# Completion tracking for the per-tile stores of the layer-1 attention output into the DRAM scratch used for the head shuffle

A Trainium2 kernel in raw Bass, reviewed for correctness before it was run.

## The reference

~~~python
import numpy as np
import jax
import jax.numpy as jnp
def _softmax(x, axis=-1):
    return jax.nn.softmax(x, axis=axis)
def _gelu(x):
    return jax.nn.gelu(x, approximate=True)
def _silu(x):
    return jax.nn.silu(x)
def _sigmoid(x):
    return jax.nn.sigmoid(x)
def _layernorm(x, axis=-1, eps=1e-05):
    m = jnp.mean(x, axis=axis, keepdims=True)
    v = jnp.var(x, axis=axis, keepdims=True)
    return (x - m) / jnp.sqrt(v + eps)
def _scatter_add(tgt, idx, src, axis=0):
    return tgt.at[idx].add(src)
def _segment_sum(src, seg, n):
    return jax.ops.segment_sum(src, seg, n)
kernel_name = 'mk_adaln_d2_jaxref_r8_6b6791'
def setup_inputs(seed: int=0):
    np.random.seed(seed)
    _w = jnp.asarray
    def _L0_attn_setup():
        import jax, jax.numpy as jnp
        import numpy as np
        import math
        B, T, E = (2, 256, 256)
        G, QPG, D = (4, 4, 128)
        def sinusoidal_pe(t, d, dtype):
            pos = jnp.arange(t, dtype=jnp.float32)[:, None]
            i = jnp.arange(0, d, 2, dtype=jnp.float32)
            inv_freq = jnp.exp(-(jnp.log(10000.0) * i / d))
            ang = pos * inv_freq
            pe = jnp.zeros((t, d), dtype=jnp.float32)
            pe = pe.at[:, 0::2].set(jnp.sin(ang)).at[:, 1::2].set(jnp.cos(ang))
            return pe.astype(dtype)
        key = jax.random.key(seed)
        ks = jax.random.split(key, 6)
        s = lambda fan_in: 1.0 / math.sqrt(fan_in)
        return {'x': jax.random.normal(ks[0], (B, T, E), dtype=jnp.float32), 'wq': jax.random.uniform(ks[1], (E, G * QPG * D), jnp.float32, -s(E), s(E)), 'bq': jax.random.uniform(ks[2], (G * QPG * D,), jnp.float32, -s(E), s(E)), 'wkv': jax.random.uniform(ks[3], (E, 2 * G * D), jnp.float32, -s(E), s(E)), 'bkv': jax.random.uniform(ks[4], (2 * G * D,), jnp.float32, -s(E), s(E)), 'wo': jax.random.uniform(ks[5], (G * QPG * D, E), jnp.float32, -s(G * QPG * D), s(G * QPG * D))}
    _L0_attn_in = _L0_attn_setup()
    def _L0_ffn_setup():
        import jax, jax.numpy as jnp
        import numpy as np
        H = 256
        I = 128
        K = 8
        E = 128
        TOPK = 4
        EPS = 1e-08
        key = jax.random.key(seed)
        ks = jax.random.split(key, 10)
        s = 0.02
        return {'x': jax.random.normal(ks[0], (4, 256, H), jnp.float32), 'w_router': jax.random.normal(ks[1], (H, E), jnp.float32) * s, 'w_gate': jax.random.normal(ks[2], (H, K * I), jnp.float32) * s, 'w_up': jax.random.normal(ks[3], (H, K * I), jnp.float32) * s, 'w_down': jax.random.normal(ks[4], (I, H), jnp.float32) * s, 'amplitudes': jax.random.normal(ks[5], (E, K, 2), jnp.float32) * 0.1, 'expert_scale': jnp.ones((E,), jnp.float32), 'shared_w_gate': jax.random.normal(ks[6], (H, 2 * I), jnp.float32) * s, 'shared_w_up': jax.random.normal(ks[7], (H, 2 * I), jnp.float32) * s, 'shared_w_down': jax.random.normal(ks[8], (2 * I, H), jnp.float32) * s}
    _L0_ffn_in = _L0_ffn_setup()
    _L0_c = _w((lambda *s: np.random.randn(*s).astype(np.float32) * 0.05)(1, 256))
    _L0_wmod = _w((lambda *s: np.random.randn(*s).astype(np.float32) * 0.05)(256, 6 * 256) * 256 ** (-0.5))
    def _L1_attn_setup():
        import jax, jax.numpy as jnp
        import numpy as np
        N_EMBD = 256
        N_HEADS = 16
        HEAD_DIM = N_EMBD // N_HEADS
        THETA = 10000.0
        def _rope_tables(seq_len, head_dim):
            inv = 1.0 / THETA ** (jnp.arange(0, head_dim, 2, dtype=jnp.float32) / head_dim)
            pos = jnp.arange(seq_len, dtype=jnp.float32)
            freqs = jnp.outer(pos, inv)
            return (jnp.cos(freqs)[None, :, None, :], jnp.sin(freqs)[None, :, None, :])
        def _apply_rope(t, cos, sin):
            B, S, H, D = t.shape
            tr = t.reshape(B, S, H, D // 2, 2)
            x0, x1 = (tr[..., 0], tr[..., 1])
            r0 = x0 * cos - x1 * sin
            r1 = x0 * sin + x1 * cos
            return jnp.stack([r0, r1], axis=-1).reshape(B, S, H, D)
        key = jax.random.key(seed)
        ks = jax.random.split(key, 9)
        B, S, E = (4, 256, N_EMBD)
        scale = 1.0 / np.sqrt(E)
        inp = {'x': jax.random.normal(ks[0], (B, S, E), dtype=jnp.float32), 'Wq': jax.random.normal(ks[1], (E, E), dtype=jnp.float32) * scale, 'bq': jnp.zeros((E,), dtype=jnp.float32), 'Wk': jax.random.normal(ks[2], (E, E), dtype=jnp.float32) * scale, 'bk': jnp.zeros((E,), dtype=jnp.float32), 'Wv': jax.random.normal(ks[3], (E, E), dtype=jnp.float32) * scale, 'bv': jnp.zeros((E,), dtype=jnp.float32), 'Wo': jax.random.normal(ks[4], (E, E), dtype=jnp.float32) * scale, 'bo': jnp.zeros((E,), dtype=jnp.float32)}
        return inp
    _L1_attn_in = _L1_attn_setup()
    def _L1_ffn_setup():
        import jax, jax.numpy as jnp
        import numpy as np
        B, S, DIM = (2, 256, 256)
        INTER = 176
        E = 8
        K = 2
        SHARED = 1
        ROUTE_SCALE = 1.0
        def _expert(xt, w1, w2, w3, cw=None):
            h = jax.nn.silu((xt @ w1.T).astype(jnp.float32)) * (xt @ w3.T).astype(jnp.float32)
            if cw is not None:
                h = cw[:, None] * h
            return h.astype(xt.dtype) @ w2.T
        key = jax.random.key(seed)
        ks = jax.random.split(key, 9)
        bf = lambda k, shape: (jax.random.normal(k, shape, dtype=jnp.float32) * 0.02).astype(jnp.bfloat16)
        return {'x': jax.random.normal(ks[0], (B, S, DIM), dtype=jnp.float32).astype(jnp.bfloat16), 'gate_w': jax.random.normal(ks[1], (E, DIM), dtype=jnp.float32) * 0.02, 'gate_b': jax.random.normal(ks[2], (E,), dtype=jnp.float32) * 0.01, 'w1': bf(ks[3], (E, INTER, DIM)), 'w2': bf(ks[4], (E, DIM, INTER)), 'w3': bf(ks[5], (E, INTER, DIM)), 'sw1': bf(ks[6], (SHARED * INTER, DIM)), 'sw2': bf(ks[7], (DIM, SHARED * INTER)), 'sw3': bf(ks[8], (SHARED * INTER, DIM))}
    _L1_ffn_in = _L1_ffn_setup()
    _L1_c = _w((lambda *s: np.random.randn(*s).astype(np.float32) * 0.05)(1, 256))
    _L1_wmod = _w((lambda *s: np.random.randn(*s).astype(np.float32) * 0.05)(256, 6 * 256) * 256 ** (-0.5))
    _d = {'L0_attn_x': _L0_attn_in['x'], 'L0_attn_wq': _L0_attn_in['wq'], 'L0_attn_bq': _L0_attn_in['bq'], 'L0_attn_wkv': _L0_attn_in['wkv'], 'L0_attn_bkv': _L0_attn_in['bkv'], 'L0_attn_wo': _L0_attn_in['wo'], 'L0_ffn_w_router': _L0_ffn_in['w_router'], 'L0_ffn_w_gate': _L0_ffn_in['w_gate'], 'L0_ffn_w_up': _L0_ffn_in['w_up'], 'L0_ffn_w_down': _L0_ffn_in['w_down'], 'L0_ffn_amplitudes': _L0_ffn_in['amplitudes'], 'L0_ffn_expert_scale': _L0_ffn_in['expert_scale'], 'L0_ffn_shared_w_gate': _L0_ffn_in['shared_w_gate'], 'L0_ffn_shared_w_up': _L0_ffn_in['shared_w_up'], 'L0_ffn_shared_w_down': _L0_ffn_in['shared_w_down'], 'L0_c': _L0_c, 'L0_wmod': _L0_wmod, 'L1_attn_Wq': _L1_attn_in['Wq'], 'L1_attn_bq': _L1_attn_in['bq'], 'L1_attn_Wk': _L1_attn_in['Wk'], 'L1_attn_bk': _L1_attn_in['bk'], 'L1_attn_Wv': _L1_attn_in['Wv'], 'L1_attn_bv': _L1_attn_in['bv'], 'L1_attn_Wo': _L1_attn_in['Wo'], 'L1_attn_bo': _L1_attn_in['bo'], 'L1_ffn_gate_w': _L1_ffn_in['gate_w'], 'L1_ffn_gate_b': _L1_ffn_in['gate_b'], 'L1_ffn_w1': _L1_ffn_in['w1'], 'L1_ffn_w2': _L1_ffn_in['w2'], 'L1_ffn_w3': _L1_ffn_in['w3'], 'L1_ffn_sw1': _L1_ffn_in['sw1'], 'L1_ffn_sw2': _L1_ffn_in['sw2'], 'L1_ffn_sw3': _L1_ffn_in['sw3'], 'L1_c': _L1_c, 'L1_wmod': _L1_wmod}
    _x0 = _d['L0_attn_x']
    _d['L0_attn_x'] = jax.random.normal(jax.random.fold_in(jax.random.key(seed), 1), (1, 1024, 256), dtype=_x0.dtype)
    del _x0
    return _d
def reference(L0_attn_x, L0_attn_wq, L0_attn_bq, L0_attn_wkv, L0_attn_bkv, L0_attn_wo, L0_ffn_w_router, L0_ffn_w_gate, L0_ffn_w_up, L0_ffn_w_down, L0_ffn_amplitudes, L0_ffn_expert_scale, L0_ffn_shared_w_gate, L0_ffn_shared_w_up, L0_ffn_shared_w_down, L0_c, L0_wmod, L1_attn_Wq, L1_attn_bq, L1_attn_Wk, L1_attn_bk, L1_attn_Wv, L1_attn_bv, L1_attn_Wo, L1_attn_bo, L1_ffn_gate_w, L1_ffn_gate_b, L1_ffn_w1, L1_ffn_w2, L1_ffn_w3, L1_ffn_sw1, L1_ffn_sw2, L1_ffn_sw3, L1_c, L1_wmod):
    def _L0_attn_ref(x, wq, bq, wkv, bkv, wo):
        import jax, jax.numpy as jnp
        import numpy as np
        import math
        B, T, E = (2, 256, 256)
        G, QPG, D = (4, 4, 128)
        def sinusoidal_pe(t, d, dtype):
            pos = jnp.arange(t, dtype=jnp.float32)[:, None]
            i = jnp.arange(0, d, 2, dtype=jnp.float32)
            inv_freq = jnp.exp(-(jnp.log(10000.0) * i / d))
            ang = pos * inv_freq
            pe = jnp.zeros((t, d), dtype=jnp.float32)
            pe = pe.at[:, 0::2].set(jnp.sin(ang)).at[:, 1::2].set(jnp.cos(ang))
            return pe.astype(dtype)
        b, t, e = x.shape
        q = (x @ wq + bq).reshape(b, t, G, QPG, D).transpose(0, 2, 3, 1, 4)
        kv = (x @ wkv + bkv).reshape(b, t, G, 1, 2 * D).transpose(0, 2, 3, 1, 4)
        k, v = (kv[..., :D], kv[..., D:])
        pe = sinusoidal_pe(t, D, x.dtype)
        q = q + pe
        k = k + pe
        scores = jnp.einsum('bgqtd,bgksd->bgqts', q, k) / math.sqrt(D)
        causal = jnp.tril(jnp.ones((t, t), dtype=bool))
        scores = jnp.where(causal, scores, -jnp.inf)
        probs = jax.nn.softmax(scores, axis=-1)
        out = jnp.einsum('bgqts,bgksd->btgqd', probs, v).reshape(b, t, G * QPG * D)
        return out @ wo
    def _L0_ffn_ref(x, w_router, w_gate, w_up, w_down, amplitudes, expert_scale, shared_w_gate, shared_w_up, shared_w_down):
        import jax, jax.numpy as jnp
        import numpy as np
        H = 256
        I = 128
        K = 8
        E = 128
        TOPK = 4
        EPS = 1e-08
        B, S, _ = x.shape
        T = B * S
        xt = x.reshape(T, H)
        probs = jax.nn.softmax(xt @ w_router, axis=-1)
        topk_p, topk_idx = jax.lax.top_k(probs, TOPK)
        topk_w = topk_p / (jnp.sum(topk_p, axis=-1, keepdims=True) + EPS)
        gate = (xt @ w_gate).reshape(T, K, I)
        up = (xt @ w_up).reshape(T, K, I)
        basis = jax.nn.silu(gate) * up
        p = amplitudes[..., 0] ** 2 + amplitudes[..., 1] ** 2
        mix = p / (jnp.sum(p, axis=-1, keepdims=True) + EPS)
        mix_sel = mix[topk_idx]
        mixed = jnp.einsum('tek,tki->tei', mix_sel, basis)
        down = jnp.einsum('tei,ih->teh', mixed, w_down)
        coeff = topk_w * expert_scale[topk_idx]
        out = jnp.einsum('teh,te->th', down, coeff)
        shared = jax.nn.silu(xt @ shared_w_gate) * (xt @ shared_w_up) @ shared_w_down
        out = out + shared
        return out.reshape(B, S, H)
    def _L1_attn_ref(x, Wq, bq, Wk, bk, Wv, bv, Wo, bo):
        import jax, jax.numpy as jnp
        import numpy as np
        N_EMBD = 256
        N_HEADS = 16
        HEAD_DIM = N_EMBD // N_HEADS
        THETA = 10000.0
        def _rope_tables(seq_len, head_dim):
            inv = 1.0 / THETA ** (jnp.arange(0, head_dim, 2, dtype=jnp.float32) / head_dim)
            pos = jnp.arange(seq_len, dtype=jnp.float32)
            freqs = jnp.outer(pos, inv)
            return (jnp.cos(freqs)[None, :, None, :], jnp.sin(freqs)[None, :, None, :])
        def _apply_rope(t, cos, sin):
            B, S, H, D = t.shape
            tr = t.reshape(B, S, H, D // 2, 2)
            x0, x1 = (tr[..., 0], tr[..., 1])
            r0 = x0 * cos - x1 * sin
            r1 = x0 * sin + x1 * cos
            return jnp.stack([r0, r1], axis=-1).reshape(B, S, H, D)
        B, S, E = x.shape
        H, D = (N_HEADS, HEAD_DIM)
        q = (x @ Wq.T + bq).reshape(B, S, H, D)
        k = (x @ Wk.T + bk).reshape(B, S, H, D)
        v = (x @ Wv.T + bv).reshape(B, S, H, D)
        cos, sin = _rope_tables(S, D)
        q = _apply_rope(q, cos, sin)
        k = _apply_rope(k, cos, sin)
        qk = jnp.einsum('bshd,bstd->bsht', q, k) / jnp.sqrt(jnp.float32(D))
        att = jax.nn.softmax(qk, axis=-1)
        out = jnp.einsum('bsht,bstd->bshd', att, v)
        out = jnp.swapaxes(out, 1, 2).reshape(B, S, E)
        return out @ Wo.T + bo
    def _L1_ffn_ref(x, gate_w, gate_b, w1, w2, w3, sw1, sw2, sw3):
        import jax, jax.numpy as jnp
        import numpy as np
        B, S, DIM = (2, 256, 256)
        INTER = 176
        E = 8
        K = 2
        SHARED = 1
        ROUTE_SCALE = 1.0
        def _expert(xt, w1, w2, w3, cw=None):
            h = jax.nn.silu((xt @ w1.T).astype(jnp.float32)) * (xt @ w3.T).astype(jnp.float32)
            if cw is not None:
                h = cw[:, None] * h
            return h.astype(xt.dtype) @ w2.T
        Bx, Sx, D = x.shape
        xt = x.reshape(-1, D)
        T = xt.shape[0]
        scores = xt.astype(jnp.float32) @ gate_w.T
        scores = jnp.sqrt(jax.nn.softplus(scores))
        biased = scores + gate_b
        _, idx = jax.lax.top_k(biased, K)
        weights = jnp.take_along_axis(scores, idx, axis=1) * ROUTE_SCALE
        cw = jnp.einsum('tk,tke->te', weights, jax.nn.one_hot(idx, E, dtype=jnp.float32))
        y = jnp.zeros((T, D), dtype=xt.dtype)
        for e in range(E):
            y = y + _expert(xt, w1[e], w2[e], w3[e], cw[:, e])
        z = _expert(xt, sw1, sw2, sw3)
        return (y + z).reshape(Bx, Sx, D)
    x = L0_attn_x
    mod = (_silu(L0_c) @ L0_wmod).reshape(L0_c.shape[0], 6, 1, -1)
    sa, ca, ga, sb, cb, gb = (mod[:, 0], mod[:, 1], mod[:, 2], mod[:, 3], mod[:, 4], mod[:, 5])
    ga = (2 * (ga >= 0) - 1) * jnp.maximum(jnp.abs(ga), 0.25)
    gb = (2 * (gb >= 0) - 1) * jnp.maximum(jnp.abs(gb), 0.25)
    h = _layernorm(x, axis=-1) * (1 + ca) + sa
    x = x + ga * _L0_attn_ref(h, L0_attn_wq, L0_attn_bq, L0_attn_wkv, L0_attn_bkv, L0_attn_wo)
    h = _layernorm(x, axis=-1) * (1 + cb) + sb
    x = x + gb * _L0_ffn_ref(h, L0_ffn_w_router, L0_ffn_w_gate, L0_ffn_w_up, L0_ffn_w_down, L0_ffn_amplitudes, L0_ffn_expert_scale, L0_ffn_shared_w_gate, L0_ffn_shared_w_up, L0_ffn_shared_w_down)
    mod = (_silu(L1_c) @ L1_wmod).reshape(L1_c.shape[0], 6, 1, -1)
    sa, ca, ga, sb, cb, gb = (mod[:, 0], mod[:, 1], mod[:, 2], mod[:, 3], mod[:, 4], mod[:, 5])
    ga = (2 * (ga >= 0) - 1) * jnp.maximum(jnp.abs(ga), 0.25)
    gb = (2 * (gb >= 0) - 1) * jnp.maximum(jnp.abs(gb), 0.25)
    h = _layernorm(x, axis=-1) * (1 + ca) + sa
    x = x + ga * _L1_attn_ref(h, L1_attn_Wq, L1_attn_bq, L1_attn_Wk, L1_attn_bk, L1_attn_Wv, L1_attn_bv, L1_attn_Wo, L1_attn_bo)
    h = _layernorm(x, axis=-1) * (1 + cb) + sb
    x = x + gb * _L1_ffn_ref(h, L1_ffn_gate_w, L1_ffn_gate_b, L1_ffn_w1, L1_ffn_w2, L1_ffn_w3, L1_ffn_sw1, L1_ffn_sw2, L1_ffn_sw3)
    return x
_drawn_inputs = setup_inputs
def setup_inputs(seed=0):
    import zlib
    import numpy as np
    out = dict(_drawn_inputs(seed))
    spreads = {'L0_ffn_expert_scale': (1.0, 0.6),
     'L1_attn_bq': (0.0, 0.8),
     'L1_attn_bk': (0.0, 0.8),
     'L1_attn_bv': (0.0, 0.696),
     'L1_attn_bo': (0.0, 0.333)}
    factors = {'L0_attn_wq': 8.0,
     'L0_attn_bq': 8.0,
     'L0_attn_wkv': 4.619,
     'L0_attn_bkv': 8.0,
     'L0_attn_wo': 4.227,
     'L0_ffn_w_router': 8.0,
     'L0_ffn_w_gate': 8.0,
     'L0_ffn_w_up': 8.0,
     'L0_ffn_w_down': 8.0,
     'L0_ffn_amplitudes': 8.0,
     'L0_ffn_shared_w_gate': 8.0,
     'L0_ffn_shared_w_up': 8.0,
     'L0_ffn_shared_w_down': 8.0,
     'L0_c': 3.87,
     'L0_wmod': 3.853,
     'L1_ffn_gate_w': 8.0,
     'L1_ffn_gate_b': 8.0,
     'L1_ffn_w1': 8.0,
     'L1_ffn_w2': 8.0,
     'L1_ffn_w3': 8.0,
     'L1_ffn_sw1': 8.0,
     'L1_ffn_sw2': 8.0,
     'L1_ffn_sw3': 8.0}
    for name, (base, spread) in spreads.items():
        noise = np.random.default_rng([zlib.crc32(name.encode()), seed]).standard_normal(out[name].shape)
        drawn = base * np.exp(spread * noise) if base else spread * noise
        out[name] = jnp.asarray(drawn.astype(out[name].dtype))
    for name, factor in factors.items():
        out[name] = (out[name] * factor).astype(out[name].dtype)
    return out
~~~

## The kernel before

This version failed with a semaphore race:

~~~text
SemaphoreRace: DVE (I-4212) waits for semaphore $197 shuffled >= 16, which can be met by SP (I-97) (incremented it to 16) and also by SP (I-99) (incremented it to 32): on hardware the wait may pass after either.
~~~

Parts that the change does not touch are left out, as marked.

~~~python
from contextlib import ExitStack
import concourse.bass as bass
from concourse import mybir
P = 128
F32 = mybir.dt.float32
BF16 = mybir.dt.bfloat16
U32 = mybir.dt.uint32
ALU = mybir.AluOpType
ACT = mybir.ActivationFunctionType
AX = mybir.AxisListType
LN_EPS = 1e-5
TOP_EPS = 1e-8
GATE_FLOOR = 0.25
def build_program(nc, d, out):
    S, E = d["x"].shape
    NT = S // P
    KE = E // P
    HQ = d["wq"].shape[1] // P
    NG = d["wkv"].shape[1] // (2 * P)
    QPG = HQ // NG
    NU = NT * HQ
    NGR = NT * NG
    NB = 8
    NX = d["wr"].shape[1]
    H1, D1 = 16, E // 16
    INTER, NE = 176, 8
    HID = INTER * (NE + 1)
    KH = -(-HID // P)
    SCALE0 = float(P) ** -0.5
    SCALE1 = float(D1) ** -0.5
    LAG = 3
    with ExitStack() as ctx:
        def sb(name, shape, dt=F32):
            return ctx.enter_context(nc.sbuf_tensor(name, shape, dt))
        def sem(name):
            return ctx.enter_context(nc.semaphore(name))
# ... lines 37 to 125 left out
        vb = slot(5, 6)[:, 1024:1536].rearrange("p (b n) -> p b n", b=2)
        ropeA = slot(6, 7)[:, 0:512]
        ropeB = slot(6, 7)[:, 512:1024]
        qkr = slot(6, 7)[:, 1024:2048].rearrange("p (b n) -> p b n", b=2)
        ssub = slot(7, 8)[:, 0:256]
        e1 = slot(7, 8)[:, 256:768].rearrange("p (b n) -> p b n", b=2)
        av = slot(7, 8)[:, 768:1280].rearrange("p (b n) -> p b n", b=2)
        avr = slot(7, 8)[:, 1280:1536]
        m1 = slot(7, 8)[:, 1536:1568].rearrange("p (b n) -> p b n", b=2)
        s1 = slot(7, 8)[:, 1568:1584]
        r1 = slot(7, 8)[:, 1584:1600]
        mixed_rows = pt_region[:, 0:NT * E].rearrange("p (t n) -> p t n", t=NT)
        aT = pt_region[:, 2048:2048 + 512].bitcast(BF16).rearrange("p (b w n) -> p b w n", b=2, w=2)
        ytmp = pt_region[:, 2560:2816]
        hc = slot(1, 3)[:, 0:2 * HID].rearrange("p (b n) -> p b n", b=2)
        hcT = slot(3, 5)[:, 0:2 * KH * P].bitcast(BF16).rearrange("p (b w n) -> p b w n", b=2, w=2)
        th1 = slot(5, 6)[:, 0:704].rearrange("p (b n) -> p b n", b=2)
        a1 = slot(5, 6)[:, 704:1408].rearrange("p (b n) -> p b n", b=2)
        cw = slot(6, 7)[:, 0:NT * NE].rearrange("p (t n) -> p t n", t=NT)
        g_s = slot(6, 7)[:, 256:320]
        g_a = slot(6, 7)[:, 320:384]
        g_b = slot(6, 7)[:, 384:448]
        g_c = slot(6, 7)[:, 448:512]
        g_m = slot(6, 7)[:, 512:576]
        g_x = slot(6, 7)[:, 576:640]
        g_i = slot(6, 7)[:, 640:704]
        g_u = slot(6, 7)[:, 704:768].bitcast(U32)
        g_r = slot(6, 7)[:, 768:832]
        psS = ctx.enter_context(nc.psum_tensor("psS", [P, 4, 512], F32))
        psT = ctx.enter_context(nc.psum_tensor("psT", [P, 2, 512], F32))
        psO = ctx.enter_context(nc.psum_tensor("psO", [P, 512], F32))
        psM = ctx.enter_context(nc.psum_tensor("psM", [P, 512], F32))
        scratch = nc.dram_tensor("head_shuffle", [H1, S, D1], F32, kind="Internal").ap()
        names_loaded = ["cs", "xa", "xb", "wmod0a", "wmod0b", "wmod1", "wkv", "wq", "peT", "bvB", "ident", "mask",
                        "bq", "bk", "wgu", "wr", "wsh", "wdn", "iota", "amp", "w1", "w3", "w2", "w1a", "b1a",
                        "rope", "gw", "mixed", "escale"]
        loaded = {n: sem("loaded_" + n) for n in names_loaded}
        wo_loaded = [sem(f"wo_loaded{c}") for c in range(4)]
        ve_chain = sem("vector_chain")
        ac_chain = sem("scalar_chain")
        po_chain = sem("pool_chain")
        cond_tanh = sem("cond_tanh")
        cond_rows = sem("cond_rows")
        mod_ps = sem("mod_ps")
        mod_rows = sem("mod_rows")
        mod_T = sem("mod_T")
        mod_done = sem("mod_done")
        var_ready = sem("var_ready")
        rstd_ready = sem("rstd_ready")
        xn_ready = sem("xn_ready")
        xn_T = sem("xn_T")
        hT_ready = sem("hT_ready")
        hlo_ready = sem("hlo_ready")
        proj_done = sem("proj_done")
        tmp_ready = sem("tmp_ready")
        tmp_used = sem("tmp_used")
        q_ready = sem("q_ready")
        vlo_ready = sem("vlo_ready")
        wo_hi = sem("wo_hi")
        wo_lo = sem("wo_lo")
        masks_ready = sem("masks_ready")
        scores = sem("scores")
        negmax_ready = sem("negmax_ready")
        exp_done = sem("exp_done")
        rinv_ready = sem("rinv_ready")
        normed = sem("normed")
        pT_ps = sem("pT_ps")
        pT_hi = sem("pT_hi")
        pT_lo = sem("pT_lo")
        pv = sem("pv")
        oT_hi = sem("oT_hi")
        oT_lo = sem("oT_lo")
        wo_done = sem("wo_done")
        res_read = sem("res_read")
        w_hi = sem("w_hi")
        w_lo = sem("w_lo")
        logit_ps = sem("logit_ps")
        neg_ready = sem("neg_ready")
        e_ready = sem("e_ready")
        coeff_ready = sem("coeff_ready")
        coT_ps = sem("coT_ps")
        coT_ready = sem("coT_ready")
        c_ps = sem("c_ps")
        c_ready = sem("c_ready")
        pair_ps = sem("pair_ps")
        tanh_ready = sem("tanh_ready")
        pair_used = sem("pair_used")
        basis_sum = sem("basis_sum")
        mix_T = sem("mix_T")
        mix_hi = sem("mix_hi")
        mix_lo = sem("mix_lo")
        down_ps = sem("down_ps")
        qkv_ps = sem("qkv_ps")
        qkv_read = sem("qkv_read")
        prod1_ready = sem("prod1_ready")
        s_sum = sem("s_sum")
        sub_ready = sem("sub_ready")
        e1_ready = sem("e1_ready")
        prod2_ready = sem("prod2_ready")
        prod2_used = sem("prod2_used")
        qkr_ready = sem("qkr_ready")
        av_ready = sem("av_ready")
        shuffled = sem("shuffled")
        a_T = sem("a_T")
        a_hi = sem("a_hi")
        a_lo = sem("a_lo")
        o_ps = sem("o_ps")
        gate_ps = sem("gate_ps")
        gate_read = sem("gate_read")
        gexp = sem("gexp")
        gabs = sem("gabs")
        sp_ready = sem("sp_ready")
        sq_ready = sem("sq_ready")
        chunk_ps = sem("chunk_ps")
        chunk_tanh = sem("chunk_tanh")
        chunk_used = sem("chunk_used")
        hc_T = sem("hc_T")
        hc_hi = sem("hc_hi")
        hc_lo = sem("hc_lo")
        moe_ps = sem("moe_ps")
        x_out = sem("x_out")
        stored = sem("stored")
        def unit(u):
            return u // HQ, u % HQ
        def chunks(i):
            return [(c, min(4, i + 1 - c)) for c in range(0, i + 1, 4)]
        chunk_end = []
        for u in range(NU):
            chunk_end.append((chunk_end[-1] if u else 0) + len(chunks(unit(u)[0])))
        proj = [("k", g, n) for n in (0,) for g in range(NG)] + [("v", i, 0) for i in range(NT // 2)]
        proj += [("k", g, 1) for g in range(NG)] + [("v", i, 0) for i in range(NT // 2, NT)]
        NKV = len(proj)
        proj += [("q", h, n) for n in range(2) for h in range(HQ)]
        MOD = [(0, 0), (0, 1), (0, 2), (1, 0), (1, 1), (1, 2)]
        WSPLIT = [(NT - 1) * HQ + 1 + 2 * n_ for n_ in range(6)]
        NCH = NE // 2 + 1
        block = ctx.enter_context(nc.Block())
        @block.sync
        def _(sp):
            sp.dma_start(cs[:, :], d["cs"]).then_inc(loaded["cs"], 16)
            xv = d["x"].rearrange("(t p) n -> p t n", p=P)
            wm = [d[f"wmod{n}"].rearrange("(k p) n -> p k n", p=P) for n in range(2)]
            sp.dma_start(wmod[:, 0, :, 0:2 * E], wm[0][:, :, 0:2 * E]).then_inc(loaded["wmod0a"], 16)
            sp.dma_start(x[:, 0:4, :], xv[:, 0:4, :]).then_inc(loaded["xa"], 16)
            sp.dma_start(ident[:, :], d["ident"]).then_inc(loaded["ident"], 16)
            sp.dma_start(x[:, 4:8, :], xv[:, 4:8, :]).then_inc(loaded["xb"], 16)
            sp.dma_start(wkv, d["wkv"].rearrange("(k p) n -> p k n", p=P)).then_inc(loaded["wkv"], 16)
            sp.dma_start(peT[:, :], d["peT"]).then_inc(loaded["peT"], 16)
            sp.dma_start(bk[:, :], d["bk"]).then_inc(loaded["bk"], 16)
            sp.dma_start(bvB[:, :], d["bv"].partition_broadcast(P)).then_inc(loaded["bvB"], 16)
            sp.dma_start(mask_f[:, :], d["mask"]).then_inc(loaded["mask"], 16)
            sp.dma_start(bq[:, :], d["bq"]).then_inc(loaded["bq"], 16)
            sp.dma_start(wq, d["wq"].rearrange("(k p) n -> p k n", p=P)).then_inc(loaded["wq"], 16)
            sp.dma_start(small[:, 0:16], d["amp"]).then_inc(loaded["amp"], 16)
            sp.dma_start(small[:, 16:17], d["escale"]).then_inc(loaded["escale"], 16)
            sp.dma_start(wmod[:, 0, :, 2 * E:6 * E], wm[0][:, :, 2 * E:6 * E]).then_inc(loaded["wmod0b"], 16)
            sp.dma_start(wmod[:, 1, :, :], wm[1]).then_inc(loaded["wmod1"], 16)
            wov = d["wo"].rearrange("(h p) n -> p h n", p=P)
            for c in range(4):
                if c >= 2:
                    sp.wait_ge(wo_lo, c - 1)
                sp.dma_start(wo_stage[:, c % 2, :, :], wov[:, 4 * c:4 * c + 4, :]).then_inc(wo_loaded[c], 16)
            sp.wait_ge(scores, 3 * HQ)
            for m, n in enumerate(("wg", "wu")):
                sp.dma_start(wgu_f[:, m, :, :], d[n].rearrange("(k p) n -> p k n", p=P)).then_inc(loaded["wgu"], 16)
            sp.wait_ge(scores, 4 * HQ)
            sp.dma_start(wr, d["wr"].rearrange("(k p) n -> p k n", p=P)).then_inc(loaded["wr"], 16)
            for m, n in enumerate(("swg", "swu")):
                sp.dma_start(wsh_f[:, :, m * E:(m + 1) * E],
                             d[n].rearrange("(k p) n -> p k n", p=P)).then_inc(loaded["wsh"], 16)
            sp.dma_start(wdn_f[:, 0:1, :], d["wd"].rearrange("(k p) n -> p k n", p=P)).then_inc(loaded["wdn"], 16)
            sp.dma_start(wdn_f[:, 1:3, :], d["swd"].rearrange("(k p) n -> p k n", p=P)).then_inc(loaded["wdn"], 16)
            sp.wait_ge(wo_done, NT)
            sp.dma_start(iota, d["iota"].partition_broadcast(P)).then_inc(loaded["iota"], 16)
            sp.dma_start(w1a_f, d["w1a"].rearrange("(k p) n -> p k n", p=P)).then_inc(loaded["w1a"], 16)
            sp.dma_start(b1a, d["b1a"].partition_broadcast(P)).then_inc(loaded["b1a"], 16)
            sp.dma_start(ropeC, d["ropeC"].rearrange("p (t n) -> p t n", t=NT)).then_inc(loaded["rope"], 16)
            sp.dma_start(ropeS, d["ropeS"].rearrange("p (t n) -> p t n", t=NT)).then_inc(loaded["rope"], 16)
            sp.dma_start(gwf, d["gw"].rearrange("(k p) n -> p k n", p=P)).then_inc(loaded["gw"], 16)
            sp.dma_start(gbB, d["gb"].partition_broadcast(P)).then_inc(loaded["gw"], 16)
            sp.dma_start(iota1, d["iota"][:, 0:NE].partition_broadcast(P)).then_inc(loaded["gw"], 16)
            sp.dma_start(w1b, d["w1"].rearrange("(k p) n -> p k n", p=P)).then_inc(loaded["w1"], 16)
            sp.dma_start(w3b, d["w3"].rearrange("(k p) n -> p k n", p=P)).then_inc(loaded["w3"], 16)
            full = HID // P
            sp.dma_start(w2b[:, 0:full, :], d["w2"][0:full * P, :].rearrange("(k p) n -> p k n", p=P)) \
                .then_inc(loaded["w2"], 16)
            sp.dma_start(w2b[0:HID - full * P, full, :], d["w2"][full * P:HID, :]).then_inc(loaded["w2"], 16)
            for t in range(NT):
                sp.wait_ge(av_ready, t + 1)
                sp.dma_start(scratch[:, t * P:(t + 1) * P, :].rearrange("h p n -> p h n"),
                             av[:, t % 2, :].rearrange("p (h n) -> p h n", h=H1)).then_inc(shuffled, 16)
            sp.wait_ge(shuffled, 16 * NT)
            rows = scratch.rearrange("h s n -> (h s n)").rearrange("(t p n) -> p t n", p=P, n=E)
            for j in range(2):
                sp.dma_start(mixed_rows[:, 4 * j:4 * j + 4, :], rows[:, 4 * j:4 * j + 4, :]) \
                    .then_inc(loaded["mixed"], 16)
            ov = out.rearrange("(t p) n -> p t n", p=P)
            for t in range(NT):
                sp.wait_ge(x_out, t + 1)
                sp.dma_start(ov[:, t, :], x[:, t, :]).then_inc(stored, 16)
            sp.wait_ge(stored, 16 * NT)
        @block.gpsimd
        def _(pool):
            g = nc.gpsimd
            n = [0]
            def link(ins):
                n[0] += 1
                ins.then_inc(po_chain, 1)
                pool.wait_ge(po_chain, n[0])
            link(g.memset(mhalf[:, :], -0.5))
            link(g.memset(half[:, :], 0.5))
            pool.wait_ge(var_ready, 1)
            g.tensor_tensor(rstd0[:, :], ve0[:, :], mhalf[:, :], ALU.pow).then_inc(rstd_ready, 1)
            def rstd_of(q):
                pool.wait_ge(var_ready, q - NT + 2)
                g.tensor_tensor(rstd[:, q % 2:q % 2 + 1], ve[:, q % 2:q % 2 + 1], mhalf[:, 0:1], ALU.pow) \
                    .then_inc(rstd_ready, 1)
            for u in range(NU):
                i, h = unit(u)
                w = (i + 1) * P
                pool.wait_ge(rinv_ready, u + 1)
                g.tensor_tensor(probs[:, u % 4, 0:w], probs[:, u % 4, 0:w],
                                rinv[:, u % 4:u % 4 + 1].to_broadcast([P, w]), ALU.mult).then_inc(normed, 1)
                if u >= 21 and (u - 21) % HQ == 0:
                    rstd_of(NT + (u - 21) // HQ)
            rstd_of(2 * NT - 1)
            for t in range(NT):
                b = t % 2
                pool.wait_ge(pair_used, 3 * t + 2)
                link(g.tensor_tensor(tree[:, 0:512], basis[:, b, 0:4, :], basis[:, b, 4:8, :], ALU.add))
                link(g.tensor_tensor(tree[:, 512:768], tree[:, 0:256], tree[:, 256:512], ALU.add))
                if t >= 2:
                    pool.wait_ge(mix_T, t - 1)
                g.tensor_tensor(mcat[:, b, 0:P], tree[:, 512:640], tree[:, 640:768], ALU.add).then_inc(basis_sum, 1)
                if t >= 1:
                    rstd_of(2 * NT + t - 1)
            rstd_of(3 * NT - 1)
            for t in range(NT):
                pool.wait_ge(e1_ready, t + 1)
                pool.wait_ge(qkr_ready, t + 1)
                if t >= 1:
                    pool.wait_ge(prod2_used, t)
                g.tensor_tensor(prod2.rearrange("p (h d t) -> p h d t", h=H1, d=D1),
                                e1[:, t % 2, :].rearrange("p (h t) -> p h t", h=H1).unsqueeze(2)
                                .to_broadcast([P, H1, D1, H1]),
                                vb[:, t % 2, :].rearrange("p (t d) -> p d t", t=H1).unsqueeze(1)
                                .to_broadcast([P, H1, D1, H1]), ALU.mult).then_inc(prod2_ready, 1)
            for t in range(NT):
                rstd_of(3 * NT + t)
            pool.wait_ge(sp_ready, 1)
            g.tensor_tensor(g_r, g_c, half[:, :], ALU.pow).then_inc(sq_ready, 1)
        @block.scalar
        def _(act):
            s = nc.scalar
            act.wait_ge(loaded["cs"], 16)
            s.activation(cth[:, :], cs[:, :], ACT.Tanh, scale=0.5).then_inc(cond_tanh, 1)
            def norm_out(q, ps, layer, which, halves):
                i = q % NT
                act.wait_ge(xn_T, q + 1)
                for k in range(KE):
                    o = which * 4
                    sh = modcol[:, layer, o + k:o + k + 1]
                    sc_ = modcol[:, layer, o + 2 + k:o + 3 + k]
                    src = ps[:, k * P:(k + 1) * P]
                    s.activation(hT[:, k, i * P:(i + 1) * P], src, ACT.Identity, bias=sh, scale=sc_) \
                        .then_inc(hT_ready, 1)
                    if halves:
                        s.activation(h_hl[:, 0, k, i * P:(i + 1) * P], src, ACT.Identity, bias=sh, scale=sc_) \
                            .then_inc(hT_ready, 1)
            act.wait_ge(mod_done, 1)
            for i in range(NT):
                norm_out(i, psT[:, i % 2, :], 0, 0, False)
            for m in range(NKV):
                kind, a, b = proj[m]
                act.wait_ge(tmp_ready, m + 1)
                if kind == "k":
                    s.activation(kT[:, a, b * 512:(b + 1) * 512], tmp[:, m % 2, :], ACT.Copy, scale=SCALE0) \
                        .then_inc(tmp_used, 1)
                else:
                    s.activation(v_hl[:, 0, a, :], tmp[:, m % 2, :], ACT.Copy).then_inc(tmp_used, 1)
            for c in range(4):
                act.wait_ge(wo_loaded[c], 16)
                s.activation(wo_hl[:, 0, 4 * c:4 * c + 4, :], wo_stage[:, c % 2, :, :], ACT.Copy).then_inc(wo_hi, 1)
            def weights_high(n_):
                if n_ < 4:
                    m, k = n_ // 2, n_ % 2
                    act.wait_ge(loaded["wgu"], 32)
                    s.activation(wgu[:, 0, m, k, :], wgu_f[:, m, k, :], ACT.Copy).then_inc(w_hi, 1)
                elif n_ == 4:
                    act.wait_ge(loaded["wsh"], 32)
                    s.activation(wsh[:, 0, :, :], wsh_f, ACT.Copy).then_inc(w_hi, 1)
                else:
                    act.wait_ge(loaded["wdn"], 32)
                    s.activation(wdn[:, 0, 0, :], wdn_f[:, 0, :], ACT.Copy).then_inc(w_hi, 1)
                    s.activation(wdn[:, 0, 1:3, :], wdn_f[:, 1:3, :], ACT.Copy, scale=0.5).then_inc(w_hi, 1)
            nh = [0]
            for st_ in range(NU + 10):
# ... lines 423 to 433 left out
                if LAG <= st_ < NU + LAG:
                    u = st_ - LAG
                    i, h = unit(u)
                    G = u // QPG
# ... lines 438 to 445 left out
                if st_ >= 8 and (st_ - 8) % QPG == 0 and (st_ - 8) // QPG < NGR:
                    G = (st_ - 8) // QPG
# ... lines 448 to 524 left out
        def _(dve):
# ... lines 526 to 663 left out
            for st_ in range(NU + 10):
# ... lines 665 to 680 left out
                if LAG <= st_ < NU + LAG:
                    u = st_ - LAG
                    i, h = unit(u)
                    G = u // QPG
# ... lines 685 to 690 left out
                if st_ >= 8 and (st_ - 8) % QPG == 0 and (st_ - 8) // QPG < NGR:
                    G = (st_ - 8) // QPG
# ... lines 693 to 714 left out
                link(v.max_index(small[:, 36:44].bitcast(U32), mx8, logit))
                link(v.tensor_copy(idx, small[:, 36:44].bitcast(U32)))
                link(v.tensor_scalar(onehot, iota, idx[:, 0:1], None, ALU.is_equal))
                for k in range(1, 4):
                    link(v.scalar_tensor_tensor(out=onehot, in0=iota, scalar=idx[:, k:k + 1], in1=onehot,
                                                op0=ALU.is_equal, op1=ALU.add))
                dve.wait_ge(e_ready, 2 * t + 2)
                link(v.tensor_scalar(den, zsum, TOP_EPS, top4, ALU.mult, ALU.add))
                link(v.reciprocal(rr, den))
                v.scalar_tensor_tensor(out=coeff, in0=eexp, scalar=rr, in1=onehot, op0=ALU.mult, op1=ALU.mult) \
                    .then_inc(coeff_ready, 1)
                dve.wait_ge(c_ps, t + 1)
                v.tensor_copy(c_tok[:, t % 2, :], psO[:, 2 * P:2 * P + NB]).then_inc(c_ready, 1)
            router(0)
            dve.wait_ge(c_ready, 1)
            for t in range(NT + 2):
                b = t % 2
                if t < NT:
                    for j in range(2):
                        p = 3 * t + j
                        dve.wait_ge(tanh_ready, p + 1)
                        link(v.scalar_tensor_tensor(out=act0[:, p % 2, :], in0=th0[:, p % 2, :], scalar=1.0,
                                                    in1=psS[:, 2 * (p % 2), :], op0=ALU.add, op1=ALU.mult))
                        if t >= 2 and j == 0:
                            dve.wait_ge(basis_sum, t - 1)
                        for k in range(4):
                            kk = 4 * j + k
                            ins = v.scalar_tensor_tensor(
                                out=basis[:, b, kk, :], in0=act0[:, p % 2, k * P:(k + 1) * P],
                                scalar=c_tok[:, b, kk:kk + 1], in1=psS[:, 2 * (p % 2) + 1, k * P:(k + 1) * P],
                                op0=ALU.mult, op1=ALU.mult)
                        ins.then_inc(pair_used, 1)
                    p = 3 * t + 2
                    dve.wait_ge(tanh_ready, p + 1)
                    link(v.scalar_tensor_tensor(out=act0[:, p % 2, 0:E], in0=th0[:, p % 2, 0:E], scalar=1.0,
                                                in1=psS[:, 2 * (p % 2), 0:E], op0=ALU.add, op1=ALU.mult))
                    if t >= 2:
                        dve.wait_ge(mix_T, t - 1)
                    v.tensor_tensor(mcat[:, b, P:3 * P], act0[:, p % 2, 0:E], psS[:, 2 * (p % 2), E:2 * E],
                                    ALU.mult).then_inc(pair_used, 1)
                if 1 <= t <= NT:
                    bb = (t - 1) % 2
                    dve.wait_ge(mix_hi, t)
                    v.tensor_tensor(mcT[:, bb, 1, :], psT[:, bb, 0:384], mcT[:, bb, 0, :], ALU.subtract) \
                        .then_inc(mix_lo, 1)
                if t + 1 < NT:
                    router(t + 1)
                    dve.wait_ge(c_ready, t + 2)
                if 2 <= t:
                    h_low(2 * NT + t - 2)
                if 1 <= t <= NT:
                    residual(2 * NT + t - 1, psM[:, 0:E], 0, 1, down_ps, t)
                    xn_later(2 * NT + t - 1)
            for k in range(KE):
                dve.wait_ge(w_hi, 8 + k)
                v.tensor_tensor(w1a[:, 1, k, :], w1a_f[:, k, :], w1a[:, 0, k, :], ALU.subtract).then_inc(w_lo, 1)
            dve.wait_ge(loaded["b1a"], 16)
            dve.wait_ge(loaded["rope"], 32)
            def score_products(t):
                b = t % 2
                dve.wait_ge(qkv_ps, t + 1)
                if t >= 2:
                    dve.wait_ge(prod2_ready, t - 1)
                link(v.tensor_tensor(qkb[:, b, :], psS[:, b, :], b1a[:, 0:2 * E], ALU.add))
                v.tensor_tensor(vb[:, b, :], psS[:, 2 + b, 0:E], b1a[:, 2 * E:3 * E], ALU.add).then_inc(qkv_read, 1)
                heads = 2 * H1
                q4 = qkb[:, b, :].rearrange("p (h d c) -> p h d c", h=heads, c=2)
                b4 = ropeB.rearrange("p (h d c) -> p h d c", h=heads, c=2)
                cos = ropeC[:, t, :].unsqueeze(1).to_broadcast([P, heads, D1])
                sin = ropeS[:, t, :].rearrange("p (d c) -> p d c", c=2)
                link(v.tensor_tensor(ropeA.rearrange("p (h d) -> p h d", h=heads),
                                     qkb[:, b, :].rearrange("p (h d) -> p h d", h=heads), cos, ALU.mult))
                for c in range(2):
                    link(v.tensor_tensor(b4[:, :, :, c], q4[:, :, :, 1 - c],
                                         sin[:, :, c].unsqueeze(1).to_broadcast([P, heads, D1 // 2]), ALU.mult))
                v.tensor_tensor(qkr[:, b, :], ropeA, ropeB, ALU.add).then_inc(qkr_ready, 1)
                dve.wait_ge(qkr_ready, t + 1)
                if t >= 2:
                    dve.wait_ge(s_sum, t - 1)
                v.tensor_tensor(prod1[:, b, :].rearrange("p (d h t) -> p d h t", d=D1, h=H1),
                                qkr[:, b, 0:E].rearrange("p (h d) -> p d h", h=H1).unsqueeze(3)
                                .to_broadcast([P, D1, H1, H1]),
                                qkr[:, b, E:2 * E].rearrange("p (t d) -> p d t", t=H1).unsqueeze(2)
                                .to_broadcast([P, D1, H1, H1]), ALU.mult).then_inc(prod1_ready, 1)
            def softmax_in(t):
                dve.wait_ge(s_sum, t + 1)
                ps = psT[:, t % 2, 0:256].rearrange("p (h t) -> p h t", h=H1)
                link(v.tensor_reduce(m1[:, t % 2, :], ps, AX.X, ALU.max))
                if t >= 1:
                    dve.wait_ge(e1_ready, t)
                v.tensor_tensor(ssub.rearrange("p (h t) -> p h t", h=H1), ps,
                                m1[:, t % 2, :].unsqueeze(2).to_broadcast([P, H1, H1]), ALU.subtract) \
                    .then_inc(sub_ready, 1)
            def weighted(t):
                b = t % 2
                dve.wait_ge(e1_ready, t + 1)
                link(v.tensor_reduce(s1, e1[:, b, :].rearrange("p (h t) -> p h t", h=H1), AX.X, ALU.add))
                link(v.reciprocal(r1, s1))
                dve.wait_ge(prod2_ready, t + 1)
                v.tensor_reduce(avr, prod2.rearrange("p (h t) -> p h t", t=H1), AX.X, ALU.add).then_inc(prod2_used, 1)
                dve.wait_ge(prod2_used, t + 1)
                if t >= 2:
                    dve.wait_ge(shuffled, 16 * (t - 1))
                v.tensor_tensor(av[:, b, :].rearrange("p (h d) -> p h d", h=H1),
                                avr.rearrange("p (h d) -> p h d", h=H1),
                                r1.unsqueeze(2).to_broadcast([P, H1, D1]), ALU.mult).then_inc(av_ready, 1)
            for t in range(NT + 2):
                if t < NT:
                    score_products(t)
                if t >= 2:
                    weighted(t - 2)
                if 1 <= t <= NT:
                    softmax_in(t - 1)
            for t in range(NT + 2):
                if t < NT:
                    dve.wait_ge(a_hi, t + 1)
                    v.tensor_tensor(aT[:, t % 2, 1, :], psT[:, t % 2, 0:E], aT[:, t % 2, 0, :], ALU.subtract) \
                        .then_inc(a_lo, 1)
                    dve.wait_ge(o_ps, t + 1)
                    link(v.tensor_tensor(ytmp, psM[:, 0:E], b1a[:, 3 * E:4 * E], ALU.add))
                    link(v.tensor_tensor(ytmp, ytmp, gates[:, 1, 0, :], ALU.mult))
                    link(v.tensor_tensor(x[:, t, :], x[:, t, :], ytmp, ALU.add))
                    q = 3 * NT + t
                    link(v.bn_stats(st[:, q % 2, :], x[:, t, :]))
                    link(v.bn_aggr(mv2[:, q % 2, :], st[:, q % 2, :]))
                    v.tensor_scalar(ve[:, q % 2:q % 2 + 1], mv2[:, q % 2, 1:2], LN_EPS, None, ALU.add) \
                        .then_inc(var_ready, 1)
                    xn_later(q)
                if 1 <= t <= NT:
                    h_low(3 * NT + t - 1)
            dve.wait_ge(gate_ps, NT)
            dve.wait_ge(loaded["gw"], 48)
            link(v.tensor_copy(g_s, psO[:, 0:NT * NE]))
            v.scalar_tensor_tensor(out=g_a, in0=g_s, scalar=-1.0, in1=g_s, op0=ALU.mult, op1=ALU.max) \
                .then_inc(gabs, 1)
            dve.wait_ge(gexp, 1)
            v.tensor_scalar(g_a, g_b, 1.0, None, ALU.add).then_inc(gabs, 1)
            dve.wait_ge(gabs, 2)
            link(v.tensor_scalar(g_m, g_a, -1.0, None, ALU.add))
            link(v.tensor_scalar(g_x, g_m, 0.0, None, ALU.is_equal))
            link(v.tensor_tensor(g_m, g_m, g_x, ALU.add))
            link(v.reciprocal(g_i, g_m))
            dve.wait_ge(gexp, 2)
            link(v.tensor_tensor(g_c, g_c, g_x, ALU.add))
            link(v.tensor_tensor(g_c, g_c, g_b, ALU.mult))
            link(v.tensor_tensor(g_c, g_c, g_i, ALU.mult))
            v.scalar_tensor_tensor(out=g_c, in0=g_s, scalar=0.0, in1=g_c, op0=ALU.max, op1=ALU.add) \
                .then_inc(sp_ready, 1)
            dve.wait_ge(sq_ready, 1)
            def tiles(a):
                return a.rearrange("p (t e) -> p t e", t=NT)
            link(v.tensor_tensor(tiles(g_x), tiles(g_r), gbB.unsqueeze(1).to_broadcast([P, NT, NE]), ALU.add))
            for t in range(NT):
                e8 = slice(t * NE, (t + 1) * NE)
                link(v.max(g_m[:, e8], g_x[:, e8]))
                link(v.max_index(g_u[:, e8], g_m[:, e8], g_x[:, e8]))
            link(v.tensor_copy(g_i, g_u))
            eq = (tiles(g_a), tiles(g_b))
            for k in range(2):
                link(v.tensor_tensor(eq[k], iota1.unsqueeze(1).to_broadcast([P, NT, NE]),
                                     tiles(g_i)[:, :, k:k + 1].to_broadcast([P, NT, NE]), ALU.is_equal))
            link(v.tensor_tensor(g_a, g_a, g_b, ALU.add))
            link(v.scalar_tensor_tensor(out=cw, in0=tiles(g_r), scalar=0.5, in1=tiles(g_a),
                                        op0=ALU.mult, op1=ALU.mult))
            for t in range(NT + 1):
                b = t % 2
                if t < NT:
                    for j in range(NCH):
                        p = NCH * t + j
                        w = 2 * INTER if j < NCH - 1 else INTER
                        dve.wait_ge(chunk_tanh, p + 1)
                        link(v.scalar_tensor_tensor(out=a1[:, p % 2, 0:w], in0=th1[:, p % 2, 0:w], scalar=1.0,
                                                    in1=psS[:, 2 * (p % 2), 0:w], op0=ALU.add, op1=ALU.mult))
                        if t >= 2 and j == 0:
                            dve.wait_ge(hc_T, 4 * (t - 1))
                        for m in range(w // INTER):
                            e = 2 * j + m
                            lo = m * INTER
                            ins = v.scalar_tensor_tensor(
                                out=hc[:, b, e * INTER:(e + 1) * INTER], in0=a1[:, p % 2, lo:lo + INTER],
                                scalar=cw[:, t, e:e + 1] if e < NE else 0.5,
                                in1=psS[:, 2 * (p % 2) + 1, lo:lo + INTER], op0=ALU.mult, op1=ALU.mult)
                        ins.then_inc(chunk_used, 1)
                if t >= 1:
                    for c in range(4):
                        m = 4 * (t - 1) + c
                        w = 4 if c < 3 else 1
                        rows_ = P if c < 3 else HID - 12 * P
                        dve.wait_ge(hc_hi, m + 1)
                        o = c * 512
                        v.tensor_tensor(hcT[0:rows_, 1 - b, 1, o:o + w * P], psT[0:rows_, m % 2, 0:w * P],
                                        hcT[0:rows_, 1 - b, 0, o:o + w * P], ALU.subtract).then_inc(hc_lo, 1)
                    residual(t - 1, psO[:, 0:E], 1, 1, moe_ps, t, last=True)
        @block.tensor
        def _(pe):
            te = nc.tensor
            def mm(out_, lhsT, rhs, start, stop):
                return te.matmul(out_, lhsT=lhsT, rhs=rhs, start=start, stop=stop)
            def three(out_, a_hi_, a_lo_, b_hi_, b_lo_, first, last):
                mm(out_, a_hi_, b_hi_, first, False)
                mm(out_, a_hi_, b_lo_, False, False)
                return mm(out_, a_lo_, b_hi_, False, last)
            def modulation(j):
                layer, third = MOD[j]
                if j:
# ... lines 920 to 975 left out
            for st_ in range(NU + 10):
# ... lines 977 to 1004 left out
                if st_ >= 7 and (st_ - 7) % QPG == 0 and (st_ - 7) // QPG < NGR:
                    G = (st_ - 7) // QPG
# ... lines 1007 to 1098 left out
            for t in range(NT):
# ... lines 1100 to 1104 left out
                for k in range(D1):
                    ins = mm(psT[:, t % 2, 0:H1 * H1], ident[:, :], prod1[:, t % 2, k * 256:(k + 1) * 256],
                             k == 0, k == D1 - 1)
                ins.then_inc(s_sum, 1)
# ... lines 1109 to 1174 left out
_INS = ["x", "cs", "wmod0", "wmod1", "wq", "bq", "wkv", "bk", "bv", "wo", "peT", "ident", "mask", "iota",
        "wr", "wg", "wu", "wd", "swg", "swu", "swd", "amp", "escale", "w1a", "b1a", "ropeC", "ropeS",
        "gw", "gb", "w1", "w3", "w2"]
def kernel(**inputs):
# ... lines 1179 to 1183 left out
    S, E, D = 1024, 256, 128
# ... lines 1185 to 1215 left out
    for name in _INS:
        v = np.ascontiguousarray(d[name])
        arrays[f"in_{name}"] = v
        aps[name] = nc.dram_tensor(f"in_{name}", v.shape, mybir.dt.from_np(v.dtype), kind="ExternalInput").ap()
    out = nc.dram_tensor("out", (S, E), F32, kind="ExternalOutput").ap()
# ... lines 1221 to 1224 left out
~~~

## The change

The layer-1 attention output goes out tile by tile from the two halves of `av` to a DRAM scratch laid out as head, sequence, dim, and comes back as the rows that the reference's swap of axes and reshape produces. Each of the eight stores now has its own completion semaphore. The Vector engine can thus wait for exactly the store that last read the `av` half it is about to overwrite. The sync engine waits for all eight before it reads the scratch back.

~~~diff
--- before.py
+++ after.py
@@ -224,9 +224,9 @@
         prod2_ready = sem("prod2_ready")
         prod2_used = sem("prod2_used")
         qkr_ready = sem("qkr_ready")
         av_ready = sem("av_ready")
-        shuffled = sem("shuffled")
+        shuffled = [sem(f"shuffled{t}") for t in range(NT)]
         a_T = sem("a_T")
         a_hi = sem("a_hi")
         a_lo = sem("a_lo")
         o_ps = sem("o_ps")
@@ -312,10 +312,11 @@
             sp.dma_start(w2b[0:HID - full * P, full, :], d["w2"][full * P:HID, :]).then_inc(loaded["w2"], 16)
             for t in range(NT):
                 sp.wait_ge(av_ready, t + 1)
                 sp.dma_start(scratch[:, t * P:(t + 1) * P, :].rearrange("h p n -> p h n"),
-                             av[:, t % 2, :].rearrange("p (h n) -> p h n", h=H1)).then_inc(shuffled, 16)
-            sp.wait_ge(shuffled, 16 * NT)
+                             av[:, t % 2, :].rearrange("p (h n) -> p h n", h=H1)).then_inc(shuffled[t], 16)
+            for t in range(NT):
+                sp.wait_ge(shuffled[t], 16)
             rows = scratch.rearrange("h s n -> (h s n)").rearrange("(t p n) -> p t n", p=P, n=E)
             for j in range(2):
                 sp.dma_start(mixed_rows[:, 4 * j:4 * j + 4, :], rows[:, 4 * j:4 * j + 4, :]) \
                     .then_inc(loaded["mixed"], 16)
@@ -813,9 +814,9 @@
                 dve.wait_ge(prod2_ready, t + 1)
                 v.tensor_reduce(avr, prod2.rearrange("p (h t) -> p h t", t=H1), AX.X, ALU.add).then_inc(prod2_used, 1)
                 dve.wait_ge(prod2_used, t + 1)
                 if t >= 2:
-                    dve.wait_ge(shuffled, 16 * (t - 1))
+                    dve.wait_ge(shuffled[t - 2], 16)
                 v.tensor_tensor(av[:, b, :].rearrange("p (h d) -> p h d", h=H1),
                                 avr.rearrange("p (h d) -> p h d", h=H1),
                                 r1.unsqueeze(2).to_broadcast([P, H1, D1]), ALU.mult).then_inc(av_ready, 1)
             for t in range(NT + 2):
~~~

## The check

The check is the build for the chip, then a run in the instruction-level simulator with its race detector on. The run must end, and the outputs must be finite and agree with the reference within bounds. The ways it can end:

A. it passes
B. a data race: two accesses to the same memory (SBUF, PSUM or DRAM) that nothing orders, a PSUM bank conflict among them
C. a semaphore race: a wait that different increments can meet, or an increment or clear that is not ordered with a wait and can change what the wait sees
D. deadlock or hang: instructions wait on each other for ever, whether the build finds the cycle, the simulator stops, or the run times out
E. NaN or inf turns up in an output or on the way
F. wrong values: finite, but they differ from the reference by more than the check allows
G. a read of memory that was never written or still holds another tile's data, or an access out of bounds
H. the build refuses the kernel: no space, an operand or instruction that the hardware rules do not allow, or a check of the builder such as low-precision accumulation
I. the chip stops the program with an error

## The review, before the run

**The reported fault.** One semaphore took 16 from each of eight stores, and two stores can be in flight at once. The wait `>= 16` at t = 2 could therefore be met by parts of both. The Trainium skill's "DMA: Bandwidth & Descriptors" gives the rule: use one semaphore per in-flight slot, because the 16 parts of a transfer finish independently.

**Counts after the change.** `shuffled[t]` receives 16 once, from the store of trip t. The Vector engine waits `shuffled[t - 2], 16` for t = 2..7, which covers indices 0..5. The sync engine waits for indices 0..7 at 16 each. Each semaphore has one producer and one threshold, so no other increment can meet the wait.

**Reuse of `av`.** Store t reads `av[:, t % 2]`, and the next writer of that half is `weighted(t + 2)`, which waits for `shuffled[t]`. Store t itself waits `av_ready >= t + 1`, which only the Vector engine raises. Safe.

**Scratch round trip.** The stores write disjoint `[h, 128 rows, 16]` blocks. Both read-backs follow all eight waits on the same engine. Flat order `(h s n)` cut into rows of 256 is the reference's swap and reshape. Safe.

**`mixed_rows` over `pt_region`.** The read-back overwrites old contents. Its issue follows `av_ready` 8, hence `e1_ready` 8, `sub_ready` 8, `s_sum` 8 and `prod2_ready` 8. Every earlier user of the attention phase is therefore ordered before it.

**Deadlock.** At trip t `score_products(t)` needs `prod2_ready >= t - 1`. Pool step t-2 needs `e1_ready` t-1 (from `softmax_in(t - 2)` in trip t-1) and `prod2_used` t-2 (from `weighted(t - 3)` in trip t-1). Both come earlier in Vector order. `weighted(tt)` needs store tt-2, whose `av_ready` was raised two trips before. The sync engine has issued its loads by then and holds nothing back. No cycle.

**Semaphore space.** The list grows from about 117 names to 124. `shuffled` was number 197 with 19 names declared after it. If numbers follow declaration order, the last lands near 223, below 256.

**Other shared DMA semaphores.** `wgu`, `wsh`, `wdn` and `rope` wait for 32, `gw` for 48 and `stored` for 128, each the full total. `w2` and `mixed` also take two transfers each, but their consumers are not shown. If the tensor engine waited for `mixed` at 16 to start on the first four tiles, the same kind of race would return there.

**Later phases.**
- `var_ready` counts agree with `q - NT + 2` up to q = 4·NT − 1.
- `ve` and `rstd` alternate by `q % 2`. A new `ve` is produced after the previous user of that slot, provided `xn_later` waits for `rstd_ready`.
- The softplus guards the case 1+u == 1: `g_x` becomes 1, so the product reduces to u. The sum is positive before the `pow`.
- Top-2 indices go through a U32 to F32 copy. The factor 0.5 in `cw`, and as the immediate for the shared expert, completes `(tanh + 1) * gate`.
- `hc` is 2·1584 = 3168 columns and `hcT` 2·13·128 = 3328. Both fit if a slot is 2048 columns, as the slices suggest. The tail of 48 rows is limited by `rows_`.
- The `hc` half for tile t waits `hc_T >= 4 * (t - 1)`, which is the end of tile t-2's transposes. Correct.

**Numerics.** Some activations and float32 weights are split into high and low BF16 parts. The layer-1 expert weights are BF16 already. That is close to float32, so expert selection should hold except at near ties.

**Least trust.** The unshown tensor-engine tail deserves the least trust: its wait on `loaded["mixed"]` and its release of the single `psM` bank between `o_ps` trips. `gate_read` is declared but no shown code raises it, and a wait on it without an increment would hang. The earlier run may not have exercised this part, so a second fault could sit there. The visible code shows none.

Chances: A 0.66, B 0.07, C 0.10, D 0.04, E 0.02, F 0.07, G 0.02, H 0.01, I 0.01.

Forecast: A.

## The result

The version passed the check.

## Why

**The reported race.** The earlier run decides this. Its message names a wait for `shuffled` >= 16 that two increments by SP can meet, one to 16 and one to 32.

The old wait was `dve.wait_ge(shuffled, 16 * (t - 1))`, and 16 · (t − 1) = 16 gives t = 2. At that point `weighted(0)` and `weighted(1)` have both raised `av_ready`, so SP may have issued stores 0 and 1. With both in flight on one count, a value of 16 could mix parts of the two. Half 0 of `av` might then have been overwritten while store 0 was still reading it.

The old sync wait, `sp.wait_ge(shuffled, 16 * NT)`, asked for the full 128, which only all eight stores together reach. It had to change only because the count was split.

**Counts now.** The store of trip t adds 16 once to `shuffled[t]`, through `.then_inc(shuffled[t], 16)`. DVE waits `shuffled[t - 2], 16` for t = 2..7, indices 0 to 5. SP waits 16 on each of indices 0 to 7. Every wait asks for the whole total of a semaphore with one producer, so no second increment can meet it.

**Reuse of `av`.** Store t−2 and `weighted(t)` use the same half, since both indices have the same parity. The new wait orders that store's read before the write. In the other direction, `sp.wait_ge(av_ready, t + 1)` holds store t until `weighted(t)` has written.

**Progress.** In DVE order `weighted(t - 2)` comes two trips before `weighted(t)`, and its `av_ready` lets SP issue store t−2. SP in turn takes its stores in order 0..7. None of these waits asks for something that lies behind it.

**Scratch read-back.** Store t writes rows `t * P:(t + 1) * P` of every head. The read-back regroups the flat head-major order, so one row tile can draw on several stores. All eight waits stand before both `mixed_rows` transfers.

**Slips that would have weakened or broken it (none run).**
- `shuffled[t - 1]` would finish without a hang but wait for a store of the other half. At t = 2 no wait would then name store t−2, the last reader of the half being overwritten.
- `shuffled[t]` would wait for a store that itself needs the `av_ready` raised after that wait, a deadlock.
- Waiting on SP only for `shuffled[NT - 1]` would leave store 6 without a wait that names it before the read-back, and DMAs from one issuing engine need not complete in issue order.

**Semaphore supply.** `shuffled` was $197. Seven more names, plus the 19 declared after it, end near $223 if numbers follow declaration order. The build accepted the result.

**Not settled.** The pass shows that the left-out lines, such as the tensor engine's wait on `loaded["mixed"]` and its use of `psM`, hold in this run, but not how they are written. It gives no margin for the numeric comparison. Nor does the earlier message say whether the old wait would have produced wrong data.

## On a chip

The new waits match the rule in the Trainium skill, "DMA: Bandwidth & Descriptors", that only the full 16 means all data has landed, so the completion tracking itself should carry over. Left open are the chip's own results for the ScalarE functions: the skill's page "ScalarE: Activation LUTs" gives a measured `exp` error of up to 165 ULP on [1, 2), and nothing shown says whether the simulator reproduces them or how near the routing's top-k choices come to ties.

## The review in hindsight

The forecast of A was right. The deciding step was "Each semaphore has one producer and one threshold, so no other increment can meet the wait", backed by the index ranges 0..5 for the Vector engine and 0..7 for the sync engine.

The second necessary step was the check for a new hang. The review saw that the `av_ready` behind store tt−2 "was raised two trips before" the wait in `weighted(tt)`, and the loop order bears that out. It also counted the semaphores and arrived near 223, which speaks against a shortage after adding seven if numbers follow declaration order.

It looked for the same pattern elsewhere and found that `wgu`, `wsh`, `wdn`, `rope`, `gw` and `stored` are waited on only at their full totals in the lines shown. It flagged `w2` and `mixed` as open, since their consumers are among the lines left out. Holding back chance for those was fair, and the pass now shows they raised no error in this run.

No real flaw affects the forecast. Some findings stay conditional, such as a slot width of 2048 columns and `xn_later` waiting for `rstd_ready`; those conditions rest on lines left out.

## What to carry to other kernels

When several DMAs that can be in flight together add to one semaphore, a wait for less than the full total can be met by parts of different transfers. Give each in-flight transfer its own semaphore, or wait only for the full total. After splitting a count into a list, check every old wait again: the waits before a buffer's reuse must cover the transfer that last read that buffer, and a wait that meant "all of them" must still cover every entry, as one wait per entry does. Then confirm that issuing each awaited transfer depends on nothing that comes after the wait, and that the semaphores still fit: the core has 256, and the runtime reserves some.
